# A change to a kernel

A Trainium2 kernel in Tile for eight cores. Each change is traced through the code before it is run; then its result is given, and at the end why.

## The inputs

From the reference program:

~~~python
kernel_name = 'mk_adaln_d1_jaxref_r8_5d3679'
~~~

The reference program's inputs, by name, type and shape, before any split over the cores:

~~~text
L0_attn_x: bfloat16 [4, 1024, 256]
L0_attn_ln1_w: bfloat16 [256]
L0_attn_in_proj_w: bfloat16 [4256, 256]
L0_attn_conv_w: bfloat16 [2176, 1, 4]
L0_attn_conv_b: bfloat16 [2176]
L0_attn_A_log: bfloat16 [32]
L0_attn_D_param: bfloat16 [32]
L0_attn_dt_bias: bfloat16 [32]
L0_attn_mnorm_w: bfloat16 [2048]
L0_attn_out_proj_w: bfloat16 [256, 2048]
L0_attn_ln2_w: bfloat16 [256]
L0_attn_mlp_in_w: bfloat16 [2048, 256]
L0_attn_mlp_out_w: bfloat16 [256, 1024]
L0_ffn_weight: bfloat16 [256, 256]
L0_ffn_rram_variation: bfloat16 [256, 256]
L0_c: bfloat16 [4, 256]
L0_wmod: bfloat16 [256, 1536]
~~~

## The kernel

This version passes the check below. Parts that the changes do not touch are left out, as marked.

~~~python
import functools
from concourse import mybir
import concourse.bass as bass
from concourse.libnrt import (
    PhysicalAddress,
    get_dma_mask_from_physical,
    logical_to_physical_core_id,
    TRN2_NUM_CORES_PER_NODE,
)
from concourse.kernels.custom_comms.operand import DstId, remote_transfer
BF = mybir.dt.bfloat16
F32 = mybir.dt.float32
F16 = mybir.dt.float16
ALU = mybir.AluOpType
AF = mybir.ActivationFunctionType
AX = mybir.AxisListType
def input_shard_spec():
    ab = ("core_a", "core_b")
    return {
        "L0_attn_x": (ab, None, None),
        "L0_c": (ab, None),
        "L0_attn_A_log": ("hbm",),
        "L0_attn_D_param": ("hbm",),
        "L0_attn_dt_bias": ("hbm",),
        "L0_attn_mnorm_w": ("hbm",),
        "L0_attn_out_proj_w": (None, "hbm"),
    }
@functools.cache
def _phys(slot):
    return [
        logical_to_physical_core_id(lg, slot, trn_type="TRN2")
        for lg in range(TRN2_NUM_CORES_PER_NODE)
    ]
def _route(arm, rank_to):
    ph = _phys(arm.node_id_4 & 1)
    lg = ph.index(arm.pa.phys)
    dst = ph[lg - lg % 8 + rank_to]
    pa = PhysicalAddress.from_phys(dst)
    return DstId(rid=pa.rid, pnc=pa.pnc), get_dma_mask_from_physical(arm.pa.phys, dst)
def _mask_to(arm, rank_from, rank_to):
    ph = _phys(arm.node_id_4 & 1)
    lg = ph.index(arm.pa.phys)
    base = lg - lg % 8
    return get_dma_mask_from_physical(ph[base + rank_from], ph[base + rank_to])
def _rank(arm):
    ph = _phys(arm.node_id_4 & 1)
    return ph.index(arm.pa.phys) % 8
def kernel(tc, ins, outs):
    nc = tc.nc
    V, S, G, T = nc.vector, nc.scalar, nc.gpsimd, nc.tensor
    i_ = {k.replace("L0_attn_", "").replace("L0_ffn_", "").replace("L0_", ""): v for k, v in ins.items()}
    pid = nc.sync.partition_id()
    q = pid % 2
    from contextlib import ExitStack
    ENG = mybir.EngineType
    es = ExitStack()
    with es:
        es.enter_context(tc.manual_schedule(engines={ENG.PE, ENG.Activation, ENG.DVE, ENG.Pool, ENG.SP}))
        P = es.enter_context(tc.sbuf_pool(name="const", bufs=1))
        W1 = es.enter_context(tc.sbuf_pool(name="w1", bufs=1))
        W2 = es.enter_context(tc.sbuf_pool(name="w2", bufs=2))
        W4 = es.enter_context(tc.sbuf_pool(name="w4", bufs=5))
        XSP = es.enter_context(tc.sbuf_pool(name="xs", bufs=1))
        PG = es.enter_context(tc.psum_pool(name="pg", bufs=2))
        PX = es.enter_context(tc.psum_pool(name="px", bufs=3))
        PY = es.enter_context(tc.psum_pool(name="py", bufs=2))
        PD = es.enter_context(tc.psum_pool(name="pd", bufs=1))
        def pg(name="pg", dt=F32, n=512):
            return PG.tile([128, n], dt, name=name, tag="pg")
        BLK = [(0, 512), (512, 256), (768, 256)]
        NB = len(BLK)
        x = i_["x"]
        xT = XSP.tile([128, 2, 1024], BF, name="xT", tag="XS2")
        ipw = i_["in_proj_w"]
        wx = P.tile([128, 2, 1024], BF, name="wx")
        wz = P.tile([128, 2, 1024], BF, name="wz")
        wbc = P.tile([128, 2, 128], BF, name="wbc")
        wdt = P.tile([128, 2, 16], BF, name="wdt")
        wmod = XSP.tile([128, 2, 1536], BF, name="wmod", tag="XS3")
        wmv = i_["wmod"][:, :].rearrange("(k p) n -> p k n", p=128)
        hv = P.tile([16, 2], BF, name="hv")
        cw = P.tile([128, 9, 4], BF, name="cw")
        cb = P.tile([128, 9], BF, name="cb")
        cwd, cbd = i_["conv_w"], i_["conv_b"]
        wo = P.tile([128, 8, 256], BF, name="wo")
        wmi = P.tile([128, 2, 2048], BF, name="wmi")
        wmo = P.tile([128, 8, 256], BF, name="wmo")
        wf = W1.tile([128, 2, 256], BF, name="wf")
        wr = W1.tile([128, 2, 256], BF, name="wr")
        xown = [P.tile([128, 2, n // 2], BF, name="xown%d" % i) for i, (_, n) in enumerate(BLK)]
        hown = [P.tile([128, 2, n // 2], BF, name="hown%d" % i) for i, (_, n) in enumerate(BLK)]
        def vecload(name, src, cols, eng):
            t = P.tile([128, cols], BF, name=name)
            eng.dma_start(out=t[:], in_=src.rearrange("(k p) -> p k", p=128))
            return t
# ... lines 96 to 115 left out
        for i, (t0, n) in enumerate(BLK):
            nc.sync.dma_start(out=xown[i][:], in_=xT[:, :, bass.ds(q * (n // 2) + t0, n // 2)])
        S.preload_act_table_set("natural_log_exp_and_others")
        onesm = P.tile([128, 128], BF, name="onesm")
        V.memset(onesm[:], 1.0 / 256.0)
        epsc = P.tile([128, 2], F32, name="epsc")
        V.memset(epsc[:, 0:1], 1e-5)
        V.memset(epsc[:, 1:2], 1e-19)
        ident = P.tile([128, 128], BF, name="ident")
# ... lines 125 to 129 left out
        cenm = P.tile([128, 2, 128], BF, name="cenm")
        V.memset(cenm[:, 0, :], -1.0 / 256.0)
        V.tensor_tensor(out=cenm[:, 1, :], in0=ident[:], in1=onesm[:], op=ALU.subtract)
        ones1 = P.tile([128, 128], BF, name="ones1")
        V.memset(ones1[:], 1.0)
        caus = P.tile([128, 64], F32, name="caus")
# ... lines 136 to 141 left out
        rmask = P.tile([128, 8, 64], BF, name="rmask")
        G.memset(rmask[:], 1.0)
        G.memset(rmask[:, :, 0:1], 0.0)
        KL8 = P.tile([128, 8, 192], F16, name="KL8")
        MV8 = P.tile([128, 16, 8, 64], F16, name="MV8")
        dgz = nc.dram_tensor("dgz", [2, 16, 16, 16, 64], F16)
        KL = [KL8[:, 4 * g : 4 * g + 4, :] for g in range(2)]
        mk = P.tile([128, 64], F16, name="mk")
        mt = P.tile([128, 64], F16, name="mt")
# ... lines 151 to 167 left out
        mhi = P.tile([128, 1], F32, name="mhi")
        mlo = P.tile([128, 1], F32, name="mlo")
        selr = P.tile([128, 16], F16, name="selr")
        idv = ident[:].rearrange("p (g e h) -> p g e h", e=2, h=16)
        V.tensor_reduce(out=mhi[:], in_=idv[:, :, 0, :], axis=AX.XY, op=ALU.add)
        V.tensor_reduce(out=mlo[:], in_=idv[:, :, 1, :], axis=AX.XY, op=ALU.add)
        V.tensor_reduce(
            out=selr[:], in_=ident[:].rearrange("p (g h) -> p h g", h=16), axis=AX.X, op=ALU.max
# ... lines 176 to 182 left out
        xn = P.tile([128, 2, 1024], BF, name="xn")
        xTs = P.tile([128, 2, 4, 8, 2, 64], BF, name="xTs")
        BT = P.tile([128, 1024], BF, name="BT")
        GC = P.tile([128, 2, 1024], BF, name="GC")
        sz = P.tile([128, 8, 1024], BF, name="sz")
        mod = P.tile([128, 12], F32, name="mod")
        ca1 = P.tile([128, 2], F32, name="ca1")
        sc = P.tile([128, 2], BF, name="sc")
        cf = P.tile([128, 2], F32, name="cf")
        def modcols(j0, j1):
            mp = pg("mp")
            for j in range(j0, j1):
                for kt in range(2):
                    T.matmul(
                        mp[:, j : j + 1], lhsT=wmod[:, kt, 128 * j : 128 * j + 128],
                        rhs=sc[:, kt : kt + 1], start=(kt == 0), stop=(kt == 1),
                    )
            V.tensor_copy(out=mod[:, j0:j1], in_=mp[:, j0:j1])
        def f32vec(name, src, cols):
            t = P.tile([128, cols], F32, name=name)
            V.tensor_copy(out=t[:], in_=src)
            return t
        def rsqrt(out, src, scale):
            lv = W1.tile([128, src.shape[-1]], F32, name="lv", tag="lv")
            S.activation(out=lv[:], in_=src, func=AF.Ln, bias=epsc[:, 0:1], scale=scale)
            S.activation(out=out, in_=lv[:], func=AF.Exp, scale=-0.5)
        nrm = [{}, {}]
        def n1(b):
            d = nrm[b]
            tk = slice(512 * b, 512 * b + 512)
            mean = pg("mean")
            for kt in range(2):
                T.matmul(mean[:], lhsT=onesm[:], rhs=xT[:, kt, tk], start=(kt == 0), stop=(kt == 1))
            d["xc"] = xc = W2.tile([128, 2, 512], BF, name="xc", tag="dty")
            d["sq"] = sq = W1.tile([128, 2, 512], BF, name="sq", tag="s%d" % b)
            for kt in range(2):
                V.tensor_tensor(out=xc[:, kt, :], in0=xT[:, kt, tk], in1=mean[:], op=ALU.subtract)
                S.activation(out=sq[:, kt, :], in_=xc[:, kt, :], func=AF.Square)
        def n2(b):
            d = nrm[b]
            xc, sq = d["xc"], d["sq"]
            var = pg("var")
            for kt in range(2):
                T.matmul(var[:], lhsT=onesm[:], rhs=sq[:, kt, :], start=(kt == 0), stop=(kt == 1))
            rs = W2.tile([128, 512], BF, name="rs")
            rsqrt(rs[:], var[:], 1.0)
            V.tensor_tensor(out=xc[:], in0=xc[:], in1=rs[:].unsqueeze(1).to_broadcast([128, 2, 512]), op=ALU.mult)
        def n3(b):
            d = nrm[b]
            xc = d["xc"]
            d["sq2"] = sq2 = W1.tile([128, 2, 512], BF, name="sq2", tag="s%d" % (2 + b))
            d["hT"] = hT = W1.tile([128, 2, 512], BF, name="hT", tag="s%d" % (4 + b))
            for kt in range(2):
                V.tensor_scalar(
                    out=hT[:, kt, :], in0=xc[:, kt, :], scalar1=ca1[:, kt : kt + 1],
                    scalar2=mod[:, kt : kt + 1], op0=ALU.mult, op1=ALU.add,
                )
                S.activation(out=sq2[:, kt, :], in_=hT[:, kt, :], func=AF.Square)
        def n4(b):
            d = nrm[b]
            hT, sq2 = d["hT"], d["sq2"]
            tk = slice(512 * b, 512 * b + 512)
            var2 = pg("var2")
            for kt in range(2):
                T.matmul(var2[:], lhsT=onesm[:], rhs=sq2[:, kt, :], start=(kt == 0), stop=(kt == 1))
            rs2 = W2.tile([128, 512], BF, name="rs2", tag="rs")
# ... lines 249 to 255 left out
        V.tensor_scalar(out=cf[:], in0=c_sb[:], scalar1=-1.0, scalar2=80.0, op0=ALU.mult, op1=ALU.min)
        S.activation(out=cf[:], in_=cf[:], func=AF.Exp)
        n1(0)
        n1(1)
        V.tensor_scalar(out=cf[:], in0=cf[:], scalar1=1.0, scalar2=None, op0=ALU.add)
        V.reciprocal(out=cf[:], in_=cf[:])
        V.tensor_tensor(out=sc[:], in0=cf[:], in1=c_sb[:], op=ALU.mult)
        modcols(0, 4)
        V.tensor_scalar(out=ca1[:], in0=mod[:, 2:4], scalar1=1.0, scalar2=None, op0=ALU.add)
        n2(0)
        n3(0)
# ... lines 267 to 270 left out
        wdt8 = P.tile([128, 2, 8, 16], BF, name="wdt8")
        V.tensor_copy(out=wdt8[:], in_=wdt[:].unsqueeze(2).to_broadcast([128, 2, 8, 16]))
        wB2 = P.tile([128, 2, 2, 64], BF, name="wB2")
        wC2 = P.tile([128, 2, 2, 64], BF, name="wC2")
        V.tensor_copy(out=wB2[:], in_=wbc[:, :, 0:64].unsqueeze(2).to_broadcast([128, 2, 2, 64]))
        V.tensor_copy(out=wC2[:], in_=wbc[:, :, 64:128].unsqueeze(2).to_broadcast([128, 2, 2, 64]))
        halo = P.tile([128, 10, 3], BF, name="halo")
        dW = P.tile([128, 10, 4, 128], BF, name="dW", tag="big")
        dup = P.tile([128, 2, 2, 64], BF, name="dup")
        sel16 = P.tile([16, 8, 16], BF, name="sel16")
        cvec = P.tile([128, 5], BF, name="cvec")
        bcf = P.tile([128, 12], F32, name="bcf")
        Alog, dtb = bcf[:, 10:11], bcf[:, 11:12]
        V.tensor_copy(out=dup[:, 0, :, :], in_=ident[:, 0:64].unsqueeze(1).to_broadcast([128, 2, 64]))
        V.tensor_copy(out=dup[:, 1, :, :], in_=ident[:, 64:128].unsqueeze(1).to_broadcast([128, 2, 64]))
        V.tensor_copy(out=sel16[:], in_=ident[0:16, 0:16].unsqueeze(1).to_broadcast([16, 8, 16]))
        V.tensor_copy(out=cvec[:, 0:4], in_=cw[:, 8, :])
        V.tensor_copy(out=cvec[:, 4:5], in_=cb[:, 8:9])
        vp = pg("vp")
        for i in range(2):
            T.matmul(vp[:, 5 * i : 5 * i + 5], lhsT=dup[:, i, :, :].rearrange("p a b -> p (a b)"), rhs=cvec[:], start=True, stop=True)
        T.matmul(vp[:, 10:12], lhsT=sel16[:].rearrange("p a b -> p (a b)"), rhs=hv[:], start=True, stop=True)
        V.tensor_copy(out=bcf[:], in_=vp[:, 0:12])
        cwf = f32vec("cwf", cw[:].rearrange("p a b -> p (a b)"), 36)
        cbf = f32vec("cbf", cb[:, 0:8], 8)
        def conv_w(k, t):
            return bcf[:, 5 * (k - 8) + t : 5 * (k - 8) + t + 1] if k >= 8 else cwf[:, 4 * k + t : 4 * k + t + 1]
        def conv_b(k):
            return bcf[:, 5 * (k - 8) + 4 : 5 * (k - 8) + 5] if k >= 8 else cbf[:, k : k + 1]
        def diag(k, eng=None):
            for t in range(4):
                (eng or V).tensor_scalar(out=dW[:, k, t, :], in0=ident[:], scalar1=conv_w(k, t), scalar2=None, op0=ALU.mult)
        diag(8)
        n4(0)
# ... lines 305 to 308 left out
        Dv = P.tile([128, 8], BF, name="Dv")
# ... lines 310 to 322 left out
        negA = P.tile([128, 1], F32, name="negA")
        cvn = [0]
        def cvt():
            cvn[0] += 1
            k = cvn[0] % 6
            if k < 3:
                return PX.tile([128, 512], F32, name="cv", tag="dps")
            if k < 5:
                return PY.tile([128, 512], F32, name="cv", tag="yp")
            return PD.tile([128, 512], F32, name="cv", tag="sp")
        def proj(lhs, tk, name):
            p = cvt() if name == "pZ" else pg(name)
            for kt in range(2):
                T.matmul(p[:], lhsT=lhs(kt), rhs=xn[:, kt, tk], start=(kt == 0), stop=(kt == 1))
            return p
        def pre(k, b):
            tk = slice(512 * b, 512 * b + 512)
            if k < 8:
                p = proj(lambda kt: wx[:, kt, 128 * k : 128 * k + 128], tk, "pX")
            else:
                w = wB2 if k == 8 else wC2
                p = proj(lambda kt: w[:, kt, :, :].rearrange("p a b -> p (a b)"), tk, "pB")
            U = W4.tile([128, 515], BF, name="U", tag="U")
            if b == 0:
                V.memset(U[:, 0:3], 0.0)
            else:
                V.tensor_copy(out=U[:, 0:3], in_=halo[:, k, :])
            V.tensor_copy(out=U[:, 3:515], in_=p[:])
# ... lines 351 to 353 left out
        def conv(k, b, U):
# ... lines 355 to 358 left out
            if k < 8:
# ... lines 360 to 362 left out
                )
            elif k == 8:
                S.activation(out=BT[:, tk], in_=p[:], func=AF.Silu, bias=conv_b(8))
            else:
                S.activation(out=GC[64:128, 0, tk], in_=p[64:128, :], func=AF.Silu, bias=conv_b(9)[64:128, :])
                S.activation(out=GC[0:64, 1, tk], in_=p[0:64, :], func=AF.Silu, bias=conv_b(9)[0:64, :])
        def zpart(b, k):
            tk = slice(512 * b, 512 * b + 512)
            p = proj(lambda kt: wz[:, kt, 128 * k : 128 * k + 128], tk, "pZ")
            S.activation(out=sz[:, k, tk], in_=p[:], func=AF.Silu)
        XS = [None, None]
        def xtrans(b):
            XS[b] = [
                XSP.tile([128, 4, 8, 128], BF, name="XS%d" % (2 * b + a), tag="XS%d" % (2 * b + a)) for a in range(2)
            ]
            for a in range(2):
                nc.sync.dma_start_transpose(
                    out=XS[b][a][:].rearrange("p k c f -> p (k c) f"),
                    in_=xTs[:, b, :, :, :, :].rearrange("p k c a s -> p (k c a s)"),
                )
        dts = [{}, {}]
        def dt1(b):
            d = dts[b]
            tk = slice(512 * b, 512 * b + 512)
            dp = pg("dp")
            for kt in range(2):
                T.matmul(dp[:], lhsT=wdt8[:, kt, :, :].rearrange("p a b -> p (a b)"), rhs=xn[:, kt, tk], start=(kt == 0), stop=(kt == 1))
            d["y"] = y = W2.tile([128, 512], F32, name="dty", tag="dty")
            ay = W1.tile([128, 512], F32, name="day", tag="s%d" % b)
# ... lines 392 to 394 left out
            S.activation(out=ay[:], in_=ay[:], func=AF.Ln, bias=1.0)
            G.tensor_tensor(out=y[:], in0=y[:], in1=ay[:], op=ALU.add)
            d["da"] = da = W1.tile([128, 512], F32, name="dda", tag="s%d" % (4 + b))
            G.tensor_scalar(out=da[:], in0=y[:], scalar1=negA[:], scalar2=-80.0, op0=ALU.mult, op1=ALU.max)
        def dt2(b):
            d = dts[b]
            y = d["y"]
            S.activation(out=y[32:64, :], in_=y[32:64, :], func=AF.Ln, bias=epsc[32:64, 1:2])
        def dt3(b):
            d = dts[b]
            y, da = d["y"], d["da"]
            cum = W1.tile([128, 512], F32, name="cum", tag="s%d" % (2 + b))
            V.tensor_tensor_scan(cum[:], rmask[:].rearrange("p a b -> p (a b)"), da[:], 0.0, op0=ALU.mult, op1=ALU.add)
            G.tensor_scalar(out=y[0:32, :], in0=cum[0:32, :], scalar1=-1.0, scalar2=None, op0=ALU.mult)
            G.tensor_copy(out=y[64:96, :], in_=cum[64:96, :])
            hi = W4.tile([128, 515], F16, name="hi", tag="U")
# ... lines 411 to 413 left out
            vt = P.tile([128, 512], F16, name="val%d" % b)
# ... lines 415 to 417 left out
        def dt4(b):
            d = dts[b]
            vt, hi, y = d["v"], d["hi"], d["y"]
            V.scalar_tensor_tensor(out=vt[0:96, :], in0=hi[0:96, 0:512], scalar=mhi[0:96, :], in1=y[0:96, :], op0=ALU.mult, op1=ALU.add)
        def fill(g, n=1):
            vt = dts[g // 2]["v"]
            g2 = 4 * (g % 2)
            sl = slice(64 * g2, 64 * g2 + 256 * n)
            G.tensor_copy(out=KL8[0:64, g2 : g2 + 4 * n, 64:128], in_=vt[0:64, sl].rearrange("p (c s) -> p c s", s=64))
            for r in range(2):
                nc.sync.dma_start(
# ... lines 429 to 431 left out
            nc.sync.dma_start(
                out=MV8[64:96, :, g2 : g2 + 4 * n, :],
                in_=dgz[:, :, :, 4 * g : 4 * g + 4 * n, :].rearrange("r q h c t -> (r q) h c t"),
            )
        Btok = P.tile([128, 16, 64], BF, name="Btok")
        def gpart(b):
            gps = pg("gps")
            bps = PG.tile([128, 8, 64], BF, name="bps", tag="pg")
            for c8 in range(8):
# ... lines 441 to 461 left out
        Dvf = P.tile([128, 8], F32, name="Dvf")
        dD = P.tile([128, 8, 128], BF, name="dD")
        ln2f = P.tile([128, 2], F32, name="ln2f")
        mnf = P.tile([128, 8], F32, name="mnf")
        cb1 = P.tile([128, 2], F32, name="cb1")
        ga = P.tile([128, 2], F32, name="ga")
        gt = P.tile([128, 2], F32, name="gt")
        scb = P.tile([128, 2, 128], BF, name="scb")
        gbr = P.tile([128, 256], F32, name="gbr")
        wfin = P.tile([128, 2, 256], BF, name="wfin")
        def guard(out, src, tmp):
            V.tensor_scalar(out=tmp, in0=src, scalar1=0.0, scalar2=2.0, op0=ALU.is_ge, op1=ALU.mult)
            V.scalar_tensor_tensor(out=out, in0=src, scalar=-1.0, in1=src, op0=ALU.mult, op1=ALU.max)
            V.tensor_scalar(out=out, in0=out, scalar1=0.25, scalar2=None, op0=ALU.max)
            V.scalar_tensor_tensor(out=out, in0=tmp, scalar=-1.0, in1=out, op0=ALU.add, op1=ALU.mult)
        def late(i):
            if i == 0:
# ... lines 479 to 481 left out
                for k in range(4):
                    V.tensor_scalar(out=dD[:, k, :], in0=ident[:], scalar1=Dvf[:, k : k + 1], scalar2=None, op0=ALU.mult)
            elif i == 1:
                for k in range(4, 8):
                    V.tensor_scalar(out=dD[:, k, :], in0=ident[:], scalar1=Dvf[:, k : k + 1], scalar2=None, op0=ALU.mult)
            elif i == 3:
                modcols(4, 12)
                V.tensor_scalar(out=cb1[:], in0=mod[:, 8:10], scalar1=1.0, scalar2=None, op0=ALU.add)
                guard(ga[:], mod[:, 4:6], gt[:])
                V.tensor_copy(out=scb[:], in_=sc[:].unsqueeze(2).to_broadcast([128, 2, 128]))
            elif i == 4:
                gp = pg("gp")
                for kt in range(2):
                    T.matmul(gp[:, 0:256], lhsT=scb[:, kt, :], rhs=wmod[:, kt, 1280:1536], start=(kt == 0), stop=(kt == 1))
                gbt = W1.tile([128, 256], F32, name="gbt", tag="s0")
                gbs = W1.tile([128, 256], F32, name="gbs", tag="s1")
                V.tensor_copy(out=gbs[:], in_=gp[:, 0:256])
                guard(gbr[:], gbs[:], gbt[:])
            elif i == 5:
                for k in range(4):
                    V.tensor_scalar(out=wo[:, k, :], in0=wo[:, k, :], scalar1=mnf[:, k : k + 1], scalar2=None, op0=ALU.mult)
            elif i == 6:
                for k in range(4, 8):
                    V.tensor_scalar(out=wo[:, k, :], in0=wo[:, k, :], scalar1=mnf[:, k : k + 1], scalar2=None, op0=ALU.mult)
            elif i == 7:
                V.tensor_scalar(out=wmi[:, 0, :], in0=wmi[:, 0, :], scalar1=ln2f[:, 0:1], scalar2=None, op0=ALU.mult)
            elif i == 8:
                V.tensor_scalar(out=wmi[:, 1, :], in0=wmi[:, 1, :], scalar1=ln2f[:, 1:2], scalar2=None, op0=ALU.mult)
        def late_ffn():
            wq = W1.tile([128, 2, 256], F32, name="wq", tag="s4")
            wq2 = W1.tile([128, 2, 256], F32, name="wq2", tag="s5")
            G.tensor_scalar(out=wq[:], in0=wf[:], scalar1=0.2, scalar2=0.6, op0=ALU.is_gt, op1=ALU.mult)
            G.tensor_scalar(out=wq2[:], in0=wf[:], scalar1=-0.2, scalar2=-0.6, op0=ALU.is_lt, op1=ALU.mult)
            G.tensor_tensor(out=wq[:], in0=wq[:], in1=wq2[:], op=ALU.add)
            G.tensor_tensor(out=wq[:], in0=wq[:], in1=wr[:], op=ALU.add)
            return wq
        S.activation(out=negA[:], in_=Alog, func=AF.Exp)
# ... lines 519 to 522 left out
        dt2(1)
        S.preload_act_table_set("silu_and_others")
        order = [8, 9, 0, 4, 1, 5, 2, 6, 3, 7]
        prev = None
# ... lines 527 to 538 left out
                dt3(1)
            if i == 9:
                dt4(0)
                fill(0, 2)
        conv(*prev)
        xtrans(0)
        for kt in range(2):
            V.tensor_scalar(out=wz[:, kt, :], in0=wz[:, kt, :], scalar1=ln1f[:, kt : kt + 1], scalar2=None, op0=ALU.mult)
        prev = None
        for i, k in enumerate(order):
            cur = (k, 1, pre(k, 1))
            if prev:
                conv(*prev)
            prev = cur
            if i == 2:
                dt4(1)
                wq = late_ffn()
            late(i)
        conv(*prev)
        xtrans(1)
        gpart(0)
        for k in range(8):
            zpart(0, k)
        V.scalar_tensor_tensor(
            out=wfin[:], in0=wq[:], scalar=0.5, in1=gbr[:].unsqueeze(1).to_broadcast([128, 2, 256]),
            op0=ALU.mult, op1=ALU.mult,
        )
        gpart(1)
        for k in range(8):
            zpart(1, k)
        hFs = [P.tile([128, 512], F32, name="hF%d" % i) for i in range(2)]
        hG = P.tile([128, 512], F32, name="hG")
        front = {}
        AHEAD = 4
        HGV = (12, 13, 14, 15)
        def f_decay(c):
            kl = KL[c // 4 % 2]
            E = W1.tile([128, 2, 512], BF, name="E", tag="s%d" % (c % 3))
            for a in range(2):
                dps = PX.tile([128, 512], F32, name="dps", tag="dps")
                lh = kl[:, c % 4, 64:192] if a == 0 else kl[:, c % 4, 0:128]
                T.matmul(
                    dps[:], lhsT=lh, rhs=MV8[:, 8 * a : 8 * a + 8, c % 8, :],
                    start=True, stop=True,
                )
                S.activation(out=E[:, a, :], in_=dps[:], func=AF.Exp)
            front[c] = {"E": E}
        aSs = P.tile([128, 16, 8], F32, name="aSs")
        dNs = P.tile([128, 16, 8], F32, name="dNs")
        aXs = {}
        def f_small(g, n=1):
            p = PX.tile([128, 2, 4 * n, 8], F32, name="small", tag="dps")
            for a in range(2):
                for c in range(4 * n):
                    cc = 4 * (g % 2) + c
                    lh = KL8[:, cc, 64:192] if a == 0 else KL8[:, cc, 0:128]
                    T.matmul(p[:, a, c, :], lhsT=lh, rhs=MV8[:, 8 * a : 8 * a + 8, cc, 63], start=True, stop=True)
            for a in range(2):
                for t, so in ((aSs, 64 * a), (dNs, 64 - 64 * a)):
                    S.activation(out=t[so : so + 64, 4 * g : 4 * g + 4 * n, :], in_=p[so : so + 64, a, :, :], func=AF.Exp)
        def f_mask(c):
            d = front[c]
            ck = slice(64 * c, 64 * c + 64)
            d["M"] = M = W1.tile([128, 2, 8, 64], BF, name="M", tag="s%d" % (3 + c % 2))
            V.tensor_tensor(
                out=M[:], in0=d["E"][:].rearrange("p a (j t) -> p a j t", t=64),
                in1=GC[:, :, ck].unsqueeze(2).to_broadcast([128, 2, 8, 64]), op=ALU.mult,
            )
        def f_scale(c):
            if c < 15:
                b, c8 = divmod(c, 8)
                aXs[c] = W4.tile([128, 515], BF, name="aX", tag="U")
                aX = aXs[c][:, 0:512].rearrange("p (a b) -> p a b", b=64)
                G.tensor_tensor(
                    out=aX.rearrange("p (k e) f -> p k e f", e=2),
                    in0=XS[b][0][:, :, c8, :].rearrange("p k (e f) -> p k e f", e=2),
                    in1=aSs[:, c, :].rearrange("p (k e) -> p k e", e=2).unsqueeze(3).to_broadcast([128, 4, 2, 64]), op=ALU.mult,
                )
        def chunk_back(c):
            b, c8 = divmod(c, 8)
            d = front.pop(c)
            M, dN = d["M"], dNs[:, c, :]
            ck = slice(64 * c, 64 * c + 64)
            if c < 15:
                aXt = aXs.pop(c)
                aX = aXt[:, 0:512].rearrange("p (a b) -> p a b", b=64)
                sp = PD.tile([128, 512], F32, name="sp", tag="sp")
                T.matmul(sp[64:128, :], lhsT=Btok[0:64, c, :], rhs=aX[0:64, :, :].rearrange("p a b -> p (a b)"), start=True, stop=True)
                T.matmul(sp[0:64, :], lhsT=Btok[64:128, c, :], rhs=aX[64:128, :, :].rearrange("p a b -> p (a b)"), start=True, stop=True)
                hF = hFs[c % 2]
                if c > 0:
                    (V if c in HGV else G).tensor_tensor(
                        out=hG[:].rearrange("p (j f) -> p j f", f=64), in0=hFs[1 - c % 2][:].rearrange("p (j f) -> p j f", f=64),
                        in1=dN.unsqueeze(2).to_broadcast([128, 8, 64]), op=ALU.mult,
                    )
                f_scale(c + AHEAD)
                if c > 0:
                    V.tensor_tensor(out=hF[:], in0=hG[:], in1=sp[:], op=ALU.add)
                else:
                    V.tensor_copy(out=hF[:], in_=sp[:])
                nb, n8 = divmod(c + 1, 8)
                hv4 = hF[:].rearrange("p (k f) -> p k f", f=128)
                S.activation(out=XS[nb][0][64:128, :, n8, :], in_=hv4[64:128], func=AF.Copy)
                S.activation(out=XS[nb][1][0:64, :, n8, :], in_=hv4[0:64], func=AF.Copy)
            yp = PY.tile([128, 8, 64], F32, name="yp", tag="yp")
            for k in range(8):
                T.matmul(yp[:, k, :], lhsT=dD[:, k, :], rhs=xTs[:, b, k % 4, c8, k // 4, :], start=(k == 0), stop=False, skip_group_check=True)
            for k in range(8):
                a, jj = divmod(k, 4)
                for e in range(2):
                    j = 2 * jj + e
                    T.matmul(
                        yp[64 * e : 64 * e + 64, k, :], lhsT=XS[b][a][:, jj, c8, 64 * e : 64 * e + 64], rhs=M[:, a, j, :],
                        start=False, stop=True, skip_group_check=True,
                    )
            d["yp"] = yp
            return yp
        gd = P.tile([64, 1024], BF, name="gd")
        def chunk_out(c, yp):
            b, c8 = divmod(c, 8)
            ck = slice(64 * c, 64 * c + 64)
            V.tensor_tensor(out=sz[:, :, ck], in0=yp[:], in1=sz[:, :, ck], op=ALU.mult)
        def chunk_sq(c):
            ck = slice(64 * c, 64 * c + 64)
            p = pg("gram")
            for k in range(8):
                T.matmul(p[0:64, 0:64], lhsT=sz[:, k, ck], rhs=sz[:, k, ck], start=(k == 0), stop=(k == 7))
            V.tensor_tensor(out=gd[:, ck], in0=p[0:64, 0:64], in1=ident[0:64, 0:64], op=ALU.mult)
        st = [P.tile([128, 2, 3, n // 2], BF, name="st%d" % i) for i, (_, n) in enumerate(BLK)]
        rv = [P.tile([128, 3, n // 2], BF, name="rv%d" % i) for i, (_, n) in enumerate(BLK)]
        own = [P.tile([128, 3, n // 2], BF, name="own%d" % i) for i, (_, n) in enumerate(BLK)]
        fin = [P.tile([128, n // 256, 256], BF, name="fin%d" % i) for i, (_, n) in enumerate(BLK)]
        gat = [nc.dram_tensor("gat%d" % i, [8, n // 256, 128, 256], BF) for i, (_, n) in enumerate(BLK)]
        pos = {}
        def out_o(i, o, h=None):
            t0, n = BLK[i]
            if h != 1:
                pos[i, o] = pg("po")
            p = pos[i, o]
            for k in range(8) if h is None else range(4 * h, 4 * h + 4):
                T.matmul(p[:, 0:n], lhsT=wo[:, k, 128 * o : 128 * o + 128], rhs=sz[:, k, t0 : t0 + n], start=(k == 0), stop=(k == 7))
            if h != 0:
                S.activation(out=st[i][:, :, o, :], in_=p[:, 0:n].rearrange("p (u t) -> p u t", u=2), func=AF.Copy)
        def out_ss(i):
            t0, n = BLK[i]
            p = pg("pss")
            T.matmul(p[:, 0:n], lhsT=ones1[0:64, :], rhs=gd[:, t0 : t0 + n], start=True, stop=True)
            V.tensor_copy(out=st[i][:, :, 2, :], in_=p[:, 0:n].rearrange("p (u t) -> p u t", u=2))
        def exchange(i):
            sem = coll.sems[i]
            for arm in tc.SwitchCoreId([ENG.Pool], n=512):
                r = _rank(arm)
                dst, mask = _route(arm, r ^ 1)
                coll.remote_dma_fused(
                    [remote_transfer(dst_ids=[dst], dma_engine_mask=mask, remote_sem=sem.sem,
                                     src=st[i][:, 1 - r % 2, :, :], dst=rv[i][:])]
                )
                coll.wait_inc(sem, bin(_mask_to(arm, r ^ 1, r)).count("1"), acquire=[rv[i][:]])
            nc.sync.dma_start(out=own[i][:], in_=st[i][:, bass.ds(q, 1), :, :].squeeze(1))
        def mm2(p, lhs, rhs, n):
            for kt in range(n):
                T.matmul(p, lhsT=lhs(kt), rhs=rhs(kt), start=(kt == 0), stop=(kt == n - 1))
        def alloc(i):
            flats = [
                XSP.tile([128, 4096], BF, name="pb%d_%d" % (i, t), tag="XS%d" % t) for t in ((0, 1), (2,), (3,))[i]
            ]
            known = {}
            pos = [0]
            def get(name, dt, *shape):
                if name not in known:
                    n = 1
                    for k in shape:
                        n *= k
                    n *= 2 if dt == F32 else 1
                    if pos[0] % 4096 + n > 4096:
                        pos[0] += 4096 - pos[0] % 4096
                    known[name] = flats[pos[0] // 4096][:, pos[0] % 4096 : pos[0] % 4096 + n]
                    pos[0] += n
                v = known[name]
                v = v.bitcast(F32) if dt == F32 else v
                return v.rearrange("p (a b) -> p a b", a=shape[0]) if len(shape) == 2 else v
            return get
        def post(i):
            m = BLK[i][1] // 2
            al = alloc(i)
            tot = al("tot", BF, 3, m)
            V.tensor_tensor(out=tot[:], in0=own[i][:], in1=rv[i][:], op=ALU.add)
            rsm = al("rsm", BF, m)
            rsqrt(rsm[:], tot[:, 2, :], 1.0 / 2048.0)
            yield
            xr = al("xr", BF, 2, m)
            V.tensor_tensor(out=xr[:], in0=tot[:, 0:2, :], in1=rsm[:].unsqueeze(1).to_broadcast([128, 2, m]), op=ALU.mult)
            V.tensor_tensor(out=xr[:], in0=xr[:], in1=hown[i][:], op=ALU.add)
            sq = al("sqp", BF, 2, m)
            S.activation(out=sq[:], in_=xr[:], func=AF.Square)
            yield
            p = pg("pv")
            mm2(p[:, 0:m], lambda k: onesm[:], lambda k: sq[:, k, :], 2)
            rsx = al("rsx", BF, m)
            rsqrt(rsx[:], p[:, 0:m], 1.0)
            xn2 = al("xn2", BF, 2, m)
            V.tensor_tensor(out=xn2[:], in0=xr[:], in1=rsx[:].unsqueeze(1).to_broadcast([128, 2, m]), op=ALU.mult)
            yield
            hg = al("hg", BF, 8, m)
            w = 512 // m
            for k0 in range(0, 8, w):
                p1 = pg("pgate")
                p2 = PX.tile([128, 512], F32, name="pup", tag="dps")
                for k in range(k0, k0 + w):
                    sl = slice(m * (k - k0), m * (k - k0) + m)
                    mm2(p1[:, sl], lambda kt: wmi[:, kt, 128 * k : 128 * k + 128], lambda kt: xn2[:, kt, :], 2)
                for k in range(k0, k0 + w):
                    sl = slice(m * (k - k0), m * (k - k0) + m)
                    mm2(p2[:, sl], lambda kt: wmi[:, kt, 1024 + 128 * k : 1024 + 128 * k + 128], lambda kt: xn2[:, kt, :], 2)
                sg = W2.tile([128, 512], BF, name="sg", tag="sg")
                S.activation(out=sg[:], in_=p1[:], func=AF.Silu)
                if k0 == 0:
                    xg = al("xg", BF, 2, m)
                    for o in range(2):
                        V.scalar_tensor_tensor(
                            out=xg[:, o, :], in0=xr[:, o, :], scalar=ga[:, o : o + 1], in1=xown[i][:, o, :],
                            op0=ALU.mult, op1=ALU.add,
                        )
                V.tensor_tensor(out=hg[:, k0 : k0 + w, :].rearrange("p a b -> p (a b)"), in0=p2[:], in1=sg[:], op=ALU.mult)
                if w == 4 or k0 % 4 == 2:
                    yield
            x1 = al("x1", BF, 2, m)
            p = pg("pmo")
            for o in range(2):
                mm2(p[:, m * o : m * o + m], lambda k: wmo[:, k, 128 * o : 128 * o + 128], lambda k: hg[:, k, :], 8)
            for o in range(2):
                V.scalar_tensor_tensor(
                    out=x1[:, o, :], in0=p[:, m * o : m * o + m], scalar=ga[:, o : o + 1], in1=xg[:, o, :],
                    op0=ALU.mult, op1=ALU.add,
                )
            yield
            pc = PY.tile([128, 2, m], F32, name="pc", tag="yp")
            for o in range(2):
                for kt in range(2):
                    T.matmul(pc[:, o, :], lhsT=cenm[:, int(o == kt), :], rhs=x1[:, kt, :], start=(kt == 0), stop=(kt == 1))
            sq = al("sqp", BF, 2, m)
            S.activation(out=sq[:], in_=pc[:], func=AF.Square)
            yield
            p = pg("pvar")
            mm2(p[:, 0:m], lambda k: onesm[:], lambda k: sq[:, k, :], 2)
            rsl = al("rsm", BF, m)
            rsqrt(rsl[:], p[:, 0:m], 1.0)
            h2 = al("h2", BF, 2, m)
            V.tensor_tensor(out=h2[:], in0=pc[:], in1=rsl[:].unsqueeze(1).to_broadcast([128, 2, m]), op=ALU.mult)
            yield
            for kt in range(2):
                V.tensor_scalar(
                    out=h2[:, kt, :], in0=h2[:, kt, :], scalar1=cb1[:, kt : kt + 1],
                    scalar2=mod[:, 6 + kt : 7 + kt], op0=ALU.mult, op1=ALU.add,
                )
            lt = al("lt", BF, 2, m)
            V.tensor_scalar(out=lt[:], in0=h2[:], scalar1=-0.33, scalar2=None, op0=ALU.is_lt)
            V.scalar_tensor_tensor(out=lt[:], in0=h2[:], scalar=0.33, in1=lt[:], op0=ALU.is_gt, op1=ALU.subtract)
            yield
            p = pg("pf")
            nt = m // 128
            for tt in range(nt):
                o = p[:, 256 * tt : 256 * tt + 256]
                for kt in range(2):
                    T.matmul(o[:, 128 * kt : 128 * kt + 128], lhsT=x1[:, kt, 128 * tt : 128 * tt + 128], rhs=ident[:], start=(tt == 0 and kt == 0), stop=False, skip_group_check=True)
                for kt in range(2):
                    T.matmul(o, lhsT=lt[:, kt, 128 * tt : 128 * tt + 128], rhs=wfin[:, kt, :], start=False, stop=(kt == 1), skip_group_check=True)
            V.tensor_copy(out=fin[i][:], in_=p[:, 0 : 256 * nt].rearrange("p (a b) -> p a b", a=nt))
        def gather(i):
            t0, n = BLK[i]
            nt = n // 256
            sem = coll.sems[NB + i]
            od = outs[0]
            nc.scalar.dma_start(out=gat[i][0, :, :, :].rearrange("t p d -> p t d"), in_=fin[i][:])
            for arm in tc.SwitchCoreId([ENG.Pool, ENG.SP], n=512):
                r = _rank(arm)
                if r:
                    dst, mask = _route(arm, 0)
                    for tt in range(nt):
                        coll.remote_dma_fused(
                            [remote_transfer(dst_ids=[dst], dma_engine_mask=mask, remote_sem=sem.sem,
                                             src=fin[i][:, tt, :], dst=gat[i][r, tt, :, :])]
                        )
                    continue
                cnt = nt * sum(bin(_mask_to(arm, k, 0)).count("1") for k in range(1, 8))
                coll.wait_inc(sem, cnt, acquire=[gat[i][:, :, :, :]])
                nc.sync.dma_start(
                    out=od[:, t0 : t0 + n, :],
                    in_=gat[i][:, :, :, :].rearrange("(b u) t p d -> b (u t p) d", u=2),
                )
        S.preload_act_table_set("natural_log_exp_and_others")
        f_small(0, 2)
        f_decay(0)
        f_mask(0)
        for c in range(AHEAD):
            f_scale(c)
        for a, rows in ((0, slice(64, 128)), (1, slice(0, 64))):
            V.memset(XS[0][a][rows, :, 0, :], 0.0)
        f_decay(1)
        coll = es.enter_context(
            tc.collective(
                replica_groups=[list(range(8))],
                shared_outs=[t[:] for t in rv] + [g[:, :, :, :] for g in gat], sems=2 * NB,
            )
        )
        gens = {}
        def step(i):
            if i not in gens:
                gens[i] = post(i)
            next(gens[i], None)
        def warm(n):
            p = PD.tile([128, 512], F32, name="warm", tag="sp")
            for _ in range(n):
                T.matmul(p[:], lhsT=ident[:], rhs=xn[:, 0, 0:512], start=True, stop=True)
        def after(c):
            if c == 1:
                fill(2)
            elif c == 3:
                f_small(2)
            elif c == 5:
                fill(3)
            elif c == 7:
                f_small(3)
            elif c == 8:
                out_o(0, 0, 0)
            elif c == 9:
                out_o(0, 0, 1)
                out_ss(0)
            elif c == 10:
                out_o(0, 1, 0)
            elif c == 11:
                out_o(0, 1, 1)
                exchange(0)
            elif c == 12:
                out_ss(1)
                out_o(1, 0)
            elif c == 13:
                out_o(1, 1)
                exchange(1)
                step(0)
            elif c == 14:
                step(0)
            elif c == 15:
                chunk_sq(15)
        for c in range(16):
            if c + 2 < 16:
                f_decay(c + 2)
            yp = chunk_back(c)
            if c + 1 < 16:
                f_mask(c + 1)
            if c > 0:
                chunk_sq(c - 1)
            chunk_out(c, yp)
            after(c)
        SL, LN = "silu_and_others", "natural_log_exp_and_others"
        out_ss(2)
        step(1)
        out_o(2, 0)
        step(0)
        step(1)
        out_o(2, 1)
        exchange(2)
        step(1)
        for op in "S 0 0 1 1 L 2 0 2 1 0 2 1 0 1 S 2 2 L w 2 0 0 g0 1 2 1 g1 w 2 2 2 g2".split():
            if op in "SL":
                S.preload_act_table_set(SL if op == "S" else LN)
            elif op == "w":
                warm(4)
            elif op[0] == "g":
                gather(int(op[1]))
            else:
                step(int(op))
~~~

## The check

Each version is built for the chip and then run in the instruction-level simulator with its race detector on. The run must end, and the outputs must be finite and agree with the reference within bounds. A version can fail by a data race, a semaphore race, a deadlock, NaN or inf, wrong values, a read of memory that it has not written, or a refusal by the build. The simulator fills memory that was never written with NaN and refuses most reads of bytes that still belong to an earlier tile. Tile gives a tile its slot at its first write; tiles of one tag take their slots in the order in which the code first writes them, while other ready work may be reordered; a deadlock over slots is found when the kernel is built.

## Change 1, to the kernel above

~~~diff
--- before.py
+++ after.py
@@ -59,7 +59,7 @@
         P = es.enter_context(tc.sbuf_pool(name="const", bufs=1))
         W1 = es.enter_context(tc.sbuf_pool(name="w1", bufs=1))
         W2 = es.enter_context(tc.sbuf_pool(name="w2", bufs=2))
-        W4 = es.enter_context(tc.sbuf_pool(name="w4", bufs=5))
+        W4 = es.enter_context(tc.sbuf_pool(name="w4", bufs=7))
         XSP = es.enter_context(tc.sbuf_pool(name="xs", bufs=1))
         PG = es.enter_context(tc.psum_pool(name="pg", bufs=2))
         PX = es.enter_context(tc.psum_pool(name="px", bufs=3))
@@ -569,8 +569,8 @@
         hFs = [P.tile([128, 512], F32, name="hF%d" % i) for i in range(2)]
         hG = P.tile([128, 512], F32, name="hG")
         front = {}
-        AHEAD = 4
-        HGV = (12, 13, 14, 15)
+        AX_AT = {0: (3,), 1: (4,), 2: (5,), 3: (6,), 4: (7, 8), 5: (9,), 6: (10,), 7: (11,), 8: (12, 13), 9: (14, 15)}
+        HGV = (8, 9, 10)
         def f_decay(c):
             kl = KL[c // 4 % 2]
             E = W1.tile([128, 2, 512], BF, name="E", tag="s%d" % (c % 3))
@@ -631,7 +631,8 @@
                         out=hG[:].rearrange("p (j f) -> p j f", f=64), in0=hFs[1 - c % 2][:].rearrange("p (j f) -> p j f", f=64),
                         in1=dN.unsqueeze(2).to_broadcast([128, 8, 64]), op=ALU.mult,
                     )
-                f_scale(c + AHEAD)
+                for ca in AX_AT.get(c, ()):
+                    f_scale(ca)
                 if c > 0:
                     V.tensor_tensor(out=hF[:], in0=hG[:], in1=sp[:], op=ALU.add)
                 else:
@@ -741,27 +742,48 @@
             yield
             hg = al("hg", BF, 8, m)
             w = 512 // m
-            for k0 in range(0, 8, w):
-                p1 = pg("pgate")
-                p2 = PX.tile([128, 512], F32, name="pup", tag="dps")
+            gt_ = {}
+            def gmm(k0):
+                if i == 1:
+                    p1 = PX.tile([128, 512], F32, name="pgate", tag="dps")
+                    p2 = PX.tile([128, 512], F32, name="pup", tag="dps") if k0 == 0 else PD.tile([128, 512], F32, name="pup", tag="sp")
+                elif i == 2 and k0 == 0:
+                    p1 = PY.tile([128, 512], F32, name="pgate", tag="yp")
+                    p2 = PY.tile([128, 512], F32, name="pup", tag="yp")
+                else:
+                    p1 = pg("pgate")
+                    p2 = PX.tile([128, 512], F32, name="pup", tag="dps") if i == 0 else pg("pup")
                 for k in range(k0, k0 + w):
                     sl = slice(m * (k - k0), m * (k - k0) + m)
                     mm2(p1[:, sl], lambda kt: wmi[:, kt, 128 * k : 128 * k + 128], lambda kt: xn2[:, kt, :], 2)
                 for k in range(k0, k0 + w):
                     sl = slice(m * (k - k0), m * (k - k0) + m)
                     mm2(p2[:, sl], lambda kt: wmi[:, kt, 1024 + 128 * k : 1024 + 128 * k + 128], lambda kt: xn2[:, kt, :], 2)
+                gt_[k0] = (p1, p2)
+            def gact(k0):
+                p1, p2 = gt_.pop(k0)
                 sg = W2.tile([128, 512], BF, name="sg", tag="sg")
                 S.activation(out=sg[:], in_=p1[:], func=AF.Silu)
-                if k0 == 0:
-                    xg = al("xg", BF, 2, m)
-                    for o in range(2):
-                        V.scalar_tensor_tensor(
-                            out=xg[:, o, :], in0=xr[:, o, :], scalar=ga[:, o : o + 1], in1=xown[i][:, o, :],
-                            op0=ALU.mult, op1=ALU.add,
-                        )
                 V.tensor_tensor(out=hg[:, k0 : k0 + w, :].rearrange("p a b -> p (a b)"), in0=p2[:], in1=sg[:], op=ALU.mult)
-                if w == 4 or k0 % 4 == 2:
-                    yield
+            xg = al("xg", BF, 2, m)
+            for o in range(2):
+                V.scalar_tensor_tensor(
+                    out=xg[:, o, :], in0=xr[:, o, :], scalar=ga[:, o : o + 1], in1=xown[i][:, o, :],
+                    op0=ALU.mult, op1=ALU.add,
+                )
+            if i == 1:
+                gmm(0)
+                gmm(4)
+                yield
+                gact(0)
+                gact(4)
+                yield
+            else:
+                for k0 in range(0, 8, w):
+                    gmm(k0)
+                    gact(k0)
+                    if w == 4 or k0 % 4 == 2:
+                        yield
             x1 = al("x1", BF, 2, m)
             p = pg("pmo")
             for o in range(2):
@@ -830,7 +852,7 @@
         f_small(0, 2)
         f_decay(0)
         f_mask(0)
-        for c in range(AHEAD):
+        for c in range(3):
             f_scale(c)
         for a, rows in ((0, slice(64, 128)), (1, slice(0, 64))):
             V.memset(XS[0][a][rows, :, 0, :], 0.0)
@@ -847,7 +869,7 @@
                 gens[i] = post(i)
             next(gens[i], None)
         def warm(n):
-            p = PD.tile([128, 512], F32, name="warm", tag="sp")
+            p = PY.tile([128, 512], F32, name="warm", tag="yp")
             for _ in range(n):
                 T.matmul(p[:], lhsT=ident[:], rhs=xn[:, 0, 0:512], start=True, stop=True)
         def after(c):
@@ -860,25 +882,26 @@
             elif c == 7:
                 f_small(3)
             elif c == 8:
-                out_o(0, 0, 0)
+                out_o(0, 0)
             elif c == 9:
-                out_o(0, 0, 1)
                 out_ss(0)
-            elif c == 10:
-                out_o(0, 1, 0)
+                out_o(0, 1)
+                exchange(0)
             elif c == 11:
-                out_o(0, 1, 1)
-                exchange(0)
+                step(0)
             elif c == 12:
                 out_ss(1)
                 out_o(1, 0)
+                step(0)
             elif c == 13:
                 out_o(1, 1)
-                exchange(1)
                 step(0)
+                S.preload_act_table_set("silu_and_others")
             elif c == 14:
                 step(0)
             elif c == 15:
+                exchange(1)
+                step(0)
                 chunk_sq(15)
         for c in range(16):
             if c + 2 < 16:
@@ -892,14 +915,10 @@
             after(c)
         SL, LN = "silu_and_others", "natural_log_exp_and_others"
         out_ss(2)
-        step(1)
         out_o(2, 0)
-        step(0)
-        step(1)
         out_o(2, 1)
         exchange(2)
-        step(1)
-        for op in "S 0 0 1 1 L 2 0 2 1 0 2 1 0 1 S 2 2 L w 2 0 0 g0 1 2 1 g1 w 2 2 2 g2".split():
+        for op in "0 0 L 1 0 1 0 1 1 0 g0 2 w 2 w 2 S 1 2 2 2 1 2 L 2 1 2 1 2 g2 1 1 g1".split():
             if op in "SL":
                 S.preload_act_table_set(SL if op == "S" else LN)
             elif op == "w":
~~~

### Trace

1. Hunks in order.
   - W4 goes from `bufs=5` to `bufs=7` (tag "U", 515 two-byte elements).
   - `AHEAD` becomes the table `AX_AT`; `HGV` becomes (8, 9, 10).
   - `chunk_back` calls `f_scale` from the table.
   - `post` splits the gate into `gmm` and `gact`. For i=1 it uses PX tag "dps" and PD tag "sp"; for i=2, PY tag "yp" and PG; for i=0, PG and PX.
   - The prologue loop is `range(3)`. `warm` moves from PD "sp" to PY "yp".
   - `after` is rearranged: exchange(0) at c=9, exchange(1) at c=15, steps of post(0) at c=11 to 15, a silu preload at c=13.
   - The tail op string is new, with gathers in the order 0, 2, 1.

2. Space. Two more slots add about 2.1 KB per partition. The printed tiles sum to roughly 140 KB for `const`, 16 for `w1`, 8 for `w2`, 7.4 for `w4` and 32.8 for `xs`, about 204 KB in units of 1000 bytes. The Trainium skill's SBUF page gives about 208 KiB usable, which is 212,992 bytes. Lines left out may hold more tiles, so the exact total cannot be formed; no overflow is shown.

3. Is every aX made exactly once, before its pop? The prologue makes 0, 1, 2. Then c=0 makes 3, c=1 makes 4, c=2 makes 5, c=3 makes 6, c=4 makes 7 and 8, c=5, 6, 7 make 9, 10, 11, c=8 makes 12 and 13, c=9 makes 14. Index 15 is dropped by `if c < 15`. Every pop from 0 to 14 finds its entry.

4. How many "U" slots are live? At c=0 there are four (0 to 3); at c=4 five (4 to 8); at c=8 six (8 to 13); at c=9 six (9 to 14). Even if the matmul on the popped tile is late, seven slots hold them. Chunk 14's tile waits for the release of chunk 7's, whose reader precedes it.

5. Does `f_scale` read XS before the state overwrites it? It reads all rows of `XS[b][0][:, :, c8, :]`, and rows 64:128 of chunk c+1 are overwritten in `chunk_back(c)`. The tightest case is index 3, made at c=0 and overwritten at c=2. Index 8 is made at c=4 and overwritten at c=7. Index 0 precedes the memset. All reads come first in program order, and Tile tracks the write after read.

6. Does `aSs` exist in time? `f_small(0, 2)` fills chunks 0 to 7. `f_small(2)` in after(3) fills 8 to 11, first used at c=4. `f_small(3)` in after(7) fills 12 to 15, first used at c=8. The new table meets both boundaries exactly, with the producer earlier.

7. `HGV`. Chunks 11 to 14 now put hG on GpSimd, behind the exchange(0) wait on Pool. Can that make a cycle? Each rank issues its send, then waits for its partner's send. Both sends read only what out_o(0,0), out_ss(0) and out_o(0,1) write, from chunks 0 to 7. Neither needs chunk 11. Chunk 10 runs on V and f_scale(14) was issued at c=9. This can stall but not cycle. The operands hFs, dNs and hG are SBUF, legal for GpSimd.

8. Exchange inputs. `chunk_sq(7)` runs in trip 8, so out_ss(0) at c=9 has gd 0 to 511. out_ss(1) at c=12 follows chunk_sq(11) in that trip. exchange(1) at c=15 follows out_ss(1) and both out_o(1). The three exchanges keep separate `coll.sems[i]`, so no increment is shared.

9. post(0) starts at c=11 in XS0 and XS1. The last users of XS[0] are in chunk 7, so those slots can be released. XS2 and XS3 serve post(1) and post(2), whose first steps come after chunk 15. Flat layout for m=256: 2816 elements, hg moved to 4096, then xg, x1, h2 and lt end at 8192, which fits two flats. xg still follows hg. For m=128 everything ends at 3456 of 4096.

10. Count the steps. Each post needs ten `next` calls to finish `fin`.
   - post(0): five in the loop (c=11 to 15), then five in the tail before g0.
   - post(2): three before S, three after it, one before L, three after; ten before g2.
   - post(1): four before S, one after S, one more, two after L, two after g2; ten before g1.
   No gather reads an unwritten fin.

11. Slots held across a yield: post(1) stage 4 takes three PX tiles and the one PD tile, and frees them only at stage 5. Does anything between ask for PX or PD? The string between is `0 g0 2 w 2 w 2 S`. Stage 10 of post(0) uses PG; stages 1 to 3 of post(2) use at most PG; `warm` uses `PY.tile([128, 512], F32, name="warm", tag="yp")`. Had `warm` stayed on PD, it would have waited behind the held tile on in-order PE. post(0)'s own PX tiles finish at c=15. No cycle.

12. PY: post(0)'s pc is read at stage 8, before the first warm. post(2) stage 4 takes both PY tiles and reads them in the same step. pc(2) is read in stage 8 before pc(1) is written. PG never holds more than two: post(2) stage 5 takes pgate and pup, both consumed at once. The sg tag has two slots for gact(0) and gact(4).

13. Matmul groups in `gmm`: each column slice closes its two matmuls before the next `start`. By the PSUM page, a later start clears bits and not data, so earlier slices survive. Each tile has its own bank, and p2 is the only PSUM input of the VectorE multiply.

14. Tables. After the preload at c=13 no f_decay remains (15 was issued in that trip), so the loop needs only Copy and Silu. Stages 1, 3 and 8 of posts 1 and 2, and stage 8 of post 0, fall under L; the Silu of posts 1 and 2 falls under S. Square under silu relies on filler functions or an inserted load; the ScalarE page says the back end loads before any activation that needs one.

15. Gather order 0, 2, 1. Rank 0 waits on Pool and SP at g2 while others send after their own stage 10. Those ranks need nothing from rank 0 beyond the exchanges, already issued. Rank 0's remaining post(1) steps use PE, ACT and DVE only, with rv[1] already received. Semaphores `NB + i` stay distinct, and each gather writes its own rows of `od`.

16. Weighing: no fault is found. The riskiest new access is the PSUM held by post(1) between `gmm(4)` and `gact(0)`; the `warm` line on PY and the absence of PX or PD users in that part of the string close it. Remaining doubt rests on the unseen space total and builder behaviour. The forecast is that the version passes.

Verdict before the run: it passes the check (chance of passing: 85 in 100).

### Result

The version passed the check.

## Why change 1 passed

A near version deadlocked:

~~~text
concourse.bass_interp.DeadlockException: Deadlock detected!
Tile warm_6212 (needed by I-6213, InstMatmult from kernel.py::874) is waiting for a slot of tag 'sp' of pool 'pd' (bufs=1); all of that tag's slots are held by pup_5154.
If the tiles on a line above must be live at the same time, raise bufs= for their tag or give some of them another tag.
Core 0, ins I-6214, InstMatmult from kernel.py::874 deadlocked waiting for instruction I-6213, InstMatmult from kernel.py::874 to start in instruction I-6214
Core 0, ins I-6215, InstMatmult from kernel.py::874 deadlocked waiting for instruction I-6214, InstMatmult from kernel.py::874 to start in instruction I-6215
[cut]
~~~

From that version to this one:

~~~diff
--- before.py
+++ after.py
@@ -870,5 +870,5 @@
             next(gens[i], None)
         def warm(n):
-            p = PD.tile([128, 512], F32, name="warm", tag="sp")
+            p = PY.tile([128, 512], F32, name="warm", tag="yp")
             for _ in range(n):
                 T.matmul(p[:], lhsT=ident[:], rhs=xn[:, 0, 0:512], start=True, stop=True)
~~~

Post(1)'s fourth step is where this could most easily have broken. `gmm(0)` and `gmm(4)` take all three "dps" slots and the single "sp" slot, then `yield`. They are read only in the fifth step, after `S`. Between the two steps the string holds `0 g0 2 w 2 w 2 S`.

In the near version `warm` asked for "sp". The message names it: `warm_6212` waits for tag 'sp' (bufs=1), held by `pup_5154`. In pool `pd`, a "pup" comes only from `gmm(4)` of post(1).

The rest of the cycle is not in the message and is likely. `manual_schedule` lists PE, ACT and DVE, so each keeps the written order. Post(2)'s third step puts its "pv" matmuls on PE behind both warms. Its `rsqrt` and `xn2` multiply need "pv" and stand on ACT and DVE ahead of post(1)'s `gact`. That `gact` alone reads the held "pup", so its release waits for the warm that waits for it.

With `PY.tile([128, 512], F32, name="warm", tag="yp")` the warms use a tag with two slots. Its last earlier user, pc of post(0), is read in that post's eighth step, before `g0`. Nothing between the two steps of post(1) then needs "dps" or "sp". The rule comes from the code and the message. The deadlock was found at build, so no program reached a chip.

The trace in hindsight. Step 11 decided it: it named the held PD tile and the `warm` line that avoids it, though it did not follow the cycle through post(2)'s "pv".

Step 5, "The tightest case is index 3", is false. Index 1 is read in the prologue and overwritten at c=0, index 2 at c=1. The order still holds.

Step 7, "behind the exchange(0) wait on Pool", is false. `coll.wait_inc` by default executes nothing and holds no engine; users of `rv[0]` wait.

Step 15, "Rank 0 waits on Pool and SP at g2", is false for Pool for the same reason. Only the `nc.sync.dma_start` that reads `gat[2]` waits.

Step 2 left the space total open because of left-out lines; the pass settles that it fits.

To carry over. When a software-pipelined stage keeps PSUM tiles across a yield, list every tile of those tags that in-order engines meet before the releasing read, warm-up matmuls included. Check that none needs a held slot.
